# A change to a kernel

A Trainium2 kernel in raw Bass. Each change is traced through the code before it is run; then its result is given, and at the end why.

## The inputs

The reference program's inputs, by name, type and shape:

~~~text
x: float32 [8, 128, 256]
ctx_2048: float32 [8, 128, 256]
mask_Bx1x2048_fk1: float32 [8, 1, 256]
mask_BxS2_bk0: bool [8, 128]
L0_xattn_Wq: float32 [128, 128]
L0_xattn_bq: float32 [128]
L0_xattn_Wk: float32 [128, 128]
L0_xattn_bk: float32 [128]
L0_xattn_Wv: float32 [128, 128]
L0_xattn_bv: float32 [128]
L0_ffn_gate_w: float32 [256, 8]
L0_ffn_gate_b: float32 [8]
L0_ffn_w1: float32 [8, 256, 1024]
L0_ffn_b1: float32 [8, 1024]
L0_ffn_w2: float32 [8, 1024, 256]
L0_ffn_b2: float32 [8, 256]
L1_xattn_context_lens: int32 [1]
L1_xattn_Wq: float32 [256, 256]
L1_xattn_bq: float32 [256]
L1_xattn_gq: float32 [256]
L1_xattn_Wk: float32 [256, 256]
L1_xattn_bk: float32 [256]
L1_xattn_gk: float32 [256]
L1_xattn_Wv: float32 [256, 256]
L1_xattn_bv: float32 [256]
L1_xattn_Wk_img: float32 [256, 256]
L1_xattn_bk_img: float32 [256]
L1_xattn_gk_img: float32 [256]
L1_xattn_Wv_img: float32 [256, 256]
L1_xattn_bv_img: float32 [256]
L1_xattn_Wo: float32 [256, 256]
L1_xattn_bo: float32 [256]
L1_ffn_W1: float32 [1024, 256]
L1_ffn_b1: float32 [1024]
L1_ffn_W2: float32 [256, 1024]
L1_ffn_b2: float32 [256]
L1_ffn_s_act1: float32 [1]
L1_ffn_s_act2: float32 [1]
L2_xattn_Wq: float32 [256, 2048]
L2_xattn_Wk: float32 [256, 2048]
L2_xattn_Wv: float32 [256, 2048]
L2_xattn_Wo: float32 [2048, 256]
L2_ffn_W: float32 [256, 256]
L2_ffn_b: float32 [256]
L2_ffn_lora_A: float32 [8, 16, 256]
L2_ffn_lora_B: float32 [8, 256, 16]
L2_ffn_gate_w: float32 [8, 256]
L2_ffn_gate_b: float32 [8]
L3_ffn_attn_norm_w: float32 [256]
L3_ffn_q_w: float32 [2048, 256]
L3_ffn_k_w: float32 [512, 256]
L3_ffn_v_w: float32 [512, 256]
L3_ffn_o_w: float32 [256, 2048]
L3_ffn_q_norm_w: float32 [128]
L3_ffn_k_norm_w: float32 [128]
L3_ffn_ffn_norm_w: float32 [256]
L3_ffn_gate_w: float32 [8, 256]
L3_ffn_wg: float32 [8, 176, 256]
L3_ffn_wu: float32 [8, 176, 256]
L3_ffn_wd: float32 [8, 256, 176]
~~~

## The kernel

This version passes the check below. Parts that the changes do not touch are left out, as marked.

~~~python
from contextlib import ExitStack
import numpy as np
import concourse.bass as bass
from concourse import mybir
F32 = mybir.dt.float32
BF16 = mybir.dt.bfloat16
U8 = mybir.dt.uint8
U32 = mybir.dt.uint32
I32 = mybir.dt.int32
ALU = mybir.AluOpType
ACT = mybir.ActivationFunctionType
AX = mybir.AxisListType
B, T, D = 8, 128, 256
NT = B * T
KD = D // 128
# ... lines 16 to 19 left out
FC = F0 // 128
# ... lines 21 to 25 left out
LN_FIRST = B
class Arena:
    def __init__(self, base):
        self.base, self.at = base, 0
    def view(self, shape, dtype=F32):
        n = int(np.prod(shape[1:]))
        words = {F32: n, BF16: (n + 1) // 2, U8: (n + 3) // 4}[dtype]
        assert self.at + words <= self.base.shape[1], (self.at + words, self.base.shape)
        flat = self.base[0:shape[0], self.at:self.at + words]
        self.at += words
        if dtype != F32:
            flat = flat.bitcast(dtype)
        if len(shape) == 2:
            return flat
        names = "abcdef"[:len(shape) - 1]
        return flat.rearrange(f"p ({' '.join(names)}) -> p {' '.join(names)}",
                              **dict(zip(names, shape[1:])))
def rows(ap, n=128):
    return ap.broadcast_to([n, ap.shape[-1]])
def build(nc, x, ctx, ctxT, mask, maskT, kvmask, a_wqT, a_wkT, a_wvT, a_bq, a_bk, a_bv, a_sel,
# ... lines 46 to 50 left out
    with ex:
# ... lines 52 to 55 left out
        P = ex.enter_context(nc.psum_tensor("P", [128, 8, 512], F32))
        X = sb("X", [128, B, D])
        XN = sb("XN", [128, B, D])
        XNT = sb("XNT", [128, KD, NT + T])
        CX = sb("CX", [128, B, D])
        CT = sb("CT", [128, KD, NT + T])
        idf = sb("idf", [128, 128])
# ... lines 63 to 70 left out
        big2 = sb("big2", [128, 10240])
        big3 = sb("big3", [128, 10800])
# ... lines 73 to 76 left out
        ln_st, ln_mv, ln_ve, ln_rs, xn_ready = map(
            sem, ("ln_st", "ln_mv", "ln_ve", "ln_rs", "xn_ready"))
        tb_pe, tb_ev = sem("tb_pe"), sem("tb_ev")
# ... lines 80 to 93 left out
        def ln_apply(dve, call, u, b):
            dve.wait_ge(ln_rs, call + 1)
            dve.tensor_scalar(XN[:, b, :], X[:, b, :], lmv[:, u, 0:1], lrs[:, u, :],
                              ALU.subtract, ALU.mult).then_inc(xn_ready, 1)
        def ln_rsqrt(pool, call, u):
            pool.wait_ge(ln_ve, call + 1)
            pool.tensor_tensor(lrs[:, u, :], lve[:, u, :], mhalf[:, 0:1], ALU.pow).then_inc(ln_rs, 1)
        def transposes_pe(pe, s, src):
            for b in range(B):
                pe.wait_ge(xn_ready, B * s + b + 1)
                if B * (s - 1) + b >= 2:
                    pe.wait_ge(tb_ev, B * (s - 1) + b - 1)
                for k in range(KD):
                    t = pe.transpose(P[:, b % 2, k * 128:k * 128 + 128],
                                     src[:, b, k * 128:k * 128 + 128], idf[:, :])
                t.then_inc(tb_pe, 1)
        def transposes_act(act, s):
            for b in range(B):
                act.wait_ge(tb_pe, B * (s - 1) + b + 1)
                act.activation(XNT[:, :, b * T:b * T + T],
                               P[:, b % 2, 0:256].rearrange("p (k t) -> p k t", k=KD),
                               ACT.Copy).then_inc(tb_ev, 1)
        a2, a3 = Arena(big2), Arena(big3)
        third = Arena(big1)
        third.at = 8192
# ... lines 119 to 155 left out
        a_ldv, a_qb, a_ve, a_ab, a_free = map(sem, ("a_ldv", "a_qb", "a_ve", "a_ab", "a_free"))
        def s0_loads(sp):
# ... lines 158 to 165 left out
            sp.dma_start(idf[:, :], ident).then_inc(ld_id, 16)
# ... lines 167 to 217 left out
        def s0_pe(pe):
            def project(n):
                pe.wait_ge(xn_ready, n + 1)
# ... lines 221 to 402 left out
        def s0_act(act):
# ... lines 404 to 411 left out
            def values(n):
# ... lines 413 to 415 left out
                act.activation(Vt.rearrange("p c d -> p (c d)"), P[:, 6, 0:256], ACT.Copy).then_inc(a_ve, 1)
# ... lines 417 to 423 left out
            def take_sums(m):
# ... lines 425 to 427 left out
                act.activation(AB.rearrange("p s t -> p (s t)"), P[:, 4, :], ACT.Copy).then_inc(a_ab, 1)
# ... lines 429 to 546 left out
        (b_ld, b_lg, b_lgT, b_lt, b_LG, b_cT, b_cTs, b_up, b_h, b_dn, b_acc) = (
            sem("b_" + n) for n in "ld lg lgT lt LG cT cTs up h dn acc".split())
# ... lines 549 to 591 left out
        def logits_pe(pe, c, weights, loaded, pe_done, act_done, turned):
            pe.wait_ge(loaded[0], loaded[1])
            for t in range(2):
                pe.wait_ge(tb_ev, B * (c - 1) + 4 * t + 4)
# ... lines 596 to 603 left out
        def logits_act(act, pe_done, act_done):
            for t in range(2):
                act.wait_ge(pe_done, t + 1)
                act.activation(lgT[:, 512 * t:512 * t + 512], P[0:NE, 2 + t, :], ACT.Copy).then_inc(act_done, 1)
# ... lines 608 to 611 left out
        def s1_rows(sp):
            sp.wait_ge(b_ld, 80)
            for b in range(B):
                sp.wait_ge(xn_ready, B + b + 1)
                sp.dma_start(XD[128 * b:128 * b + 128, :], XN[:, b, :]).then_inc(b_xd, 16)
# ... lines 617 to 619 left out
        def s1_sp(sp):
            def weights1(j, e):
                sp.dma_start(w1x[j % 3], b_w1[bass.ds(e, 1)].rearrange("a p n -> p (a n)")).then_inc(b_w[j % 3], 16)
            def weights2(j, e):
                sp.dma_start(w2x[j % 3], b_w2[bass.ds(e, 1)].rearrange("a p (f d) -> p (a f) d", f=FC)).then_inc(
                    b_w[j % 3], 16)
            sp.wait_ge(b_pos, POS0 + 8)
            for j in range(NB):
                e = sp.value_load(eb[0:1, j:j + 1], min_val=0, max_val=NE - 1)
                if j >= 3:
                    sp.wait_ge(b_h, FC * (j - 2))
# ... lines 631 to 649 left out
        def s1_pe(pe):
# ... lines 651 to 684 left out
            def up(j):
                pe.wait_ge(b_w[j % 3], 32 * (j // 3) + 32)
                pe.wait_ge(b_xt, XT0 + j + 1)
                if j >= 2:
                    pe.wait_ge(b_h, FC * (j - 1))
# ... lines 690 to 695 left out
            def down(j):
                if j >= 2:
                    pe.wait_ge(b_y, Y0 + j - 1)
                for f in range(FC):
                    pe.wait_ge(b_h, FC * j + f + 1)
# ... lines 701 to 713 left out
        def s1_act(act):
# ... lines 715 to 721 left out
            for j in range(NB):
                for f in range(FC):
                    if f % 4 == 0:
                        act.wait_ge(b_up, FC * j + f + 4)
# ... lines 726 to 729 left out
        def s1_dve(dve):
# ... lines 731 to 795 left out
            def turned(j):
                dve.wait_ge(b_tr, TR0 + j + 1)
                if j >= 2:
                    dve.wait_ge(b_up, FC * (j - 1))
# ... lines 800 to 808 left out
        def first_half(dve, b):
            signal, at = b_ga[b // 2]
            dve.wait_ge(signal, at + 32)
# ... lines 812 to 855 left out
        def before(n, k=1, j=None):
# ... lines 857 to 862 left out
        ar3.at = 2304
# ... lines 864 to 871 left out
        d_hf = ar2.view([128, FC, T])
        d_hq = ar2.view([128, FC, T], BF16)
        d_tmp = ar2.view([128, D])
# ... lines 875 to 879 left out
        after = Arena(big3)
        after.at = ar3.at
# ... lines 882 to 884 left out
        d_w1q, d_w2q = low3.view([128, KD, F0], BF16), low3.view([128, FC, D], BF16)
        d_all = low3.view([128, 2 * 128])
        d_bt = [ar3.view([128, D]) for _ in range(3)] + [sm.view([128, D]) for _ in range(2)]
        d_b2b = d_bt[0]
        d_b1c = sm.view([128, FC])
        d_bs = [sm.view([128, FC]) for _ in range(4)]
        d_sc = sm.view([128, 16])
        d_am = sm.view([128, 2])
        SCRM = nc.dram_tensor("scr_m", (128, 2), F32, kind="Internal").ap()
        (d_ld, d_st, d_q, d_up, d_h, d_hs, d_hq_, d_dn, d_yb, d_acc) = (
            sem("d_" + n) for n in "ld st q up h hs hq dn yb acc".split())
        c_m = [sm.view([128, 8]) for _ in range(2)]
        c_sst, c_vet, c_rst = (sm.view([128, 2, 2]) for _ in range(3))
        (c_ld, c_pj, c_tr, c_s, c_t, c_pv, c_y, c_qkf, c_v, c_qkn, c_mx, c_PTv, c_rz, c_o, c_x, c_ss, c_qkT, c_exp,
# ... lines 899 to 909 stand in the diff
                             (cwo, c_wo.rearrange("(k p) n -> p k n", p=128)), (cbqk, rows(c_bqk)),
                             (cgqk, rows(c_gqk)), (cbv, rows(c_bv)), (cbo, rows(c_bo)), (hm, head16)):
                sp.dma_start(dst, src).then_inc(c_ld, 16)
            for dst, src in ((d_w1f, d_w1.rearrange("(k p) f -> p k f", p=128)),
                             (d_w2f, d_w2.rearrange("(f p) d -> p f d", p=128)), (d_b1c, d_b1), (d_b2b, rows(d_b2)),
                             (d_sc[:, 0:1], rows(d_s1)), (d_sc[:, 1:2], rows(d_s2))):
                sp.dma_start(dst, src).then_inc(d_ld, 16)
        D_READY = 43
        def prepare(dve, j):
            ts, tt = dve.tensor_scalar, dve.tensor_tensor
            w1, w2 = d_w1f.rearrange("p k f -> p (k f)"), d_w2f.rearrange("p f d -> p (f d)")
            q1, q2 = d_w1q.rearrange("p k f -> p (k f)"), d_w2q.rearrange("p f d -> p (f d)")
# ... lines 922 to 973 left out
            elif j == 18:
                signed(d_b1c, d_sc[:, 12:13], b1r, b1s, 25)
            elif j == 19:
                limit(d_b2b, d_sc[:, 11:12], b2a_, 30)
            elif j == 20:
                rounded(b2a_, b2r, b2m, 34)
            elif j == 21:
                signed(d_b2b, d_sc[:, 9:10], b2r, b2s, 39)
        QK_BANK, V_BANK = ([4 * (n == 1) + i for n in range(B)] for i in range(2))
        def s23_pe(pe):
            def project_context(n):
                if n >= 2:
# ... lines 986 to 992 stand in the diff
                                  stop=(k == KD - 1))
            def project_rows(n):
                pe.wait_ge(tb_ev, B + n + 1)
                for k in range(KD):
                    t = pe.matmul(P[:, QK_BANK[n], 0:D], XNT[:, k, n * T:n * T + T], cw[:, k, 0:D], start=(k == 0),
                                  stop=(k == KD - 1))
                t.then_inc(c_pj, 1)
            def turn_routed(b):
                pe.wait_ge(xn_ready, 2 * B + b + 1)
                if b > 0:
                    pe.wait_ge(tb_ev, B + b)
                for k in range(KD):
                    t = pe.transpose(P[:, 7, k * T:k * T + T], XN[:, b, k * 128:k * 128 + 128], idf[:, :])
                t.then_inc(tb_pe, 1)
# ... lines 1007 to 1011 left out
            def scores(h):
# ... lines 1013 to 1015 left out
                if h == 1:
                    pe.wait_ge(c_qkT, 2)
                    pe.wait_ge(c_v, 2)
# ... lines 1019 to 1032 left out
            def weigh(h):
# ... lines 1034 to 1036 left out
                pe.wait_ge(c_v, n + 1)
                if c == 0 and n > 0:
                    pe.wait_ge(c_x, n)
                for what in range(2):
                    for i in range(2):
                        for r in range(4):
                            j = 2 * r + i
                            t = pe.matmul(P[32 * r:32 * r + 32, 6, c * D + what * T:c * D + what * T + T],
                                          c_one[:, i, :] if what else c_vp[n % 3][:, 8 * c + j, :],
                                          c_pt[h % 2][:, j, :], start=(i == 0), stop=(i == 1))
                t.then_inc(c_pv, 1)
            def output(n):
                pe.wait_ge(c_o, 2 * n + 2)
# ... lines 1050 to 1079 stand in the diff
            project_context(1)
            turn_routed(0)
            for w in WINDOWS:
                k, odd = divmod(w, 2)
                if 0 <= w + 1 < HALVES:
                    scores(w + 1)
                if 0 <= w < HALVES:
                    turn_probs(w)
                if not odd:
                    if 0 <= k - 1 < B:
                        output(k - 1)
                    if 0 <= k - 3 < B:
                        down(k - 3)
                    if 2 <= k + 2 < B:
                        project_context(k + 2)
                        project_rows(k + 2)
                    elif k == -2:
# ... lines 1097 to 1103 stand in the diff
                        project_rows(1)
                if 0 <= k - 2 < B:
                    up(k - 2, odd)
                if 0 <= w < HALVES:
# ... lines 1108 to 1113 stand in the diff
                if h >= 2:
                    act.wait_ge(c_pv, h - 1)
                act.activation(c_pt[h % 2][:, 0:4, :].rearrange("p j t -> p (j t)"), P[:, 2 + 2 * (h % 2), :],
                               ACT.Copy).then_inc(c_PT, 1)
# ... lines 1118 to 1134 left out
            def copy_qk(n):
                act.wait_ge(c_tr, n + 1)
                if n >= 2:
# ... lines 1138 to 1153 stand in the diff
                act.wait_ge(tb_pe, B + b + 1)
                act.activation(XNT[:, :, b * T:b * T + T], P[:, 7, 0:D].rearrange("p (k t) -> p k t", k=KD),
                               ACT.Copy).then_inc(tb_ev, 1)
            act.wait_ge(d_st, D_READY)
            copy_routed(0)
            for w in WINDOWS:
                k, odd = divmod(w, 2)
                if 0 <= w < HALVES:
                    copy_probs(w)
                if 0 <= w + 1 < HALVES:
                    exps(w + 1)
                if not odd:
                    if 0 <= k + 2 < B:
# ... lines 1167 to 1179 stand in the diff
                if n > 0:
                    dve.wait_ge(c_ss, n)
                    dve.wait_ge(c_qkn, n)
                dve.tensor_tensor(c_qk.rearrange("p a d -> p (a d)"), P[:, QK_BANK[n], :], cbqk, ALU.add).then_inc(c_qkf, 1)
            def values(n):
# ... lines 1185 to 1190 left out
                t.then_inc(c_v, 1)
# ... lines 1192 to 1200 left out
            def maxima(h):
# ... lines 1202 to 1204 left out
                bank = 2 + 2 * (h % 2)
# ... lines 1206 to 1213 left out
            def divide(h):
# ... lines 1215 to 1224 left out
            def apply(what, n):
                i = LN23[what, n]
                ln_apply(dve, LN_FIRST + 2 * B + i, i % 2, n)
            def add(n):
                dve.wait_ge(c_y, n + 1)
                dve.wait_ge(c_cb, n + 2)
                dve.tensor_tensor(X[:, n, :], X[:, n, :], P[:, 6, 0:D], ALU.add).then_inc(c_x, 1)
                moments("attend", n, (c_x, n + 1))
            def quantise(n, i):
                h = d_hf[:, 4 * i:4 * i + 4, :].rearrange("p f t -> p (f t)")
                dve.wait_ge(d_h, 2 * n + i + 1)
                dve.tensor_scalar(h, h, 15.0, ROUND, ALU.min, ALU.add).then_inc(d_hs, 1)
                dve.wait_ge(d_hs, 2 * n + i + 1)
                if n > 0:
                    dve.wait_ge(d_dn, n)
                dve.tensor_scalar(d_hq[:, 4 * i:4 * i + 4, :].rearrange("p f t -> p (f t)"), h, ROUND, None,
                                  ALU.subtract).then_inc(d_hq_, 1)
            def feed(n):
# ... lines 1243 to 1249 stand in the diff
                moments("feed", n, (d_acc, n + 1))
            first_half(dve, 0)
# ... lines 1252 to 1255 left out
            for w in WINDOWS:
                k, odd = divmod(w, 2)
                if 0 <= w - 1 < HALVES:
                    divide(w - 1)
                if 0 <= w + 1 < HALVES:
# ... lines 1261 to 1263 left out
                if not odd:
# ... lines 1265 to 1268 left out
                    if 0 <= k - 1 < B:
                        apply("attend", k - 1)
                    if 0 <= k - 3 < B:
                        apply("feed", k - 3)
# ... lines 1273 to 1275 left out
                else:
                    if 0 <= k + 2 < B:
                        normalise(k + 2)
                    if 0 <= k - 2 < B:
                        quantise(k - 2, 0)
# ... lines 1281 to 1286 stand in the diff
                if n >= 2:
                    pool.wait_ge(c_qkn, n - 1)
# ... lines 1289 to 1300 left out
            def bias(n):
# ... lines 1302 to 1308 stand in the diff
                pool.wait_ge(d_q, 3 * n + 2)
                if n >= 2:
                    pool.wait_ge(d_up, 2 * n - 2)
                pool.tensor_scalar(d_xq[n % 2], d_xt, ROUND, None, ALU.subtract).then_inc(d_q, 1)
            def routed(b):
                ln_rsqrt(pool, LN_FIRST + B + b, b % 2)
# ... lines 1315 to 1326 left out
            for w in WINDOWS:
# ... lines 1328 to 1330 left out
                if not odd:
                    if 0 <= k - 1 < B:
                        ln_rsqrt(pool, LN_FIRST + 2 * B + LN23["attend", k - 1], LN23["attend", k - 1] % 2)
                    if 0 <= k - 3 < B:
                        ln_rsqrt(pool, LN_FIRST + 2 * B + LN23["feed", k - 3], LN23["feed", k - 3] % 2)
# ... lines 1336 to 1339 left out
                else:
                    if 0 <= k < B:
                        bias(k)
                    if 0 <= k + 2 < B:
# ... lines 1344 to 1356 stand in the diff
        SCALE = float(HD ** -0.5)
        NF = D + 128 + NE
        f_ws = fr2.view([128, KD, NF])
        f_lbs = fr2.view([128, D])
        f_bs = fr2.view([128, NF])
        f_XA, f_xc, f_xaT = (fr2.view([128, 128]) for _ in range(3))
        f_tmp = fr2.view([128, D])
        (f_ld, f_pj, f_one, f_x1, f_g, f_ex, f_c, f_t, f_T, f_y, f_x2) = (
            sem("f_" + n) for n in "ld pj one x1 g ex c t T y x2".split())
        m_u8 = fr2.view([128, NT], U8)
        m_mul = fr2.view([128, NT])
# ... lines 1368 to 1376 left out
        h_an, h_fn = fr2.view([128, D]), fr2.view([128, D])
        h_qw, h_kw, h_c, h_sn, h_ca = (fr2.view([128, 128]) for _ in range(5))
        h_Cq, h_Sq, h_Ck, h_Sk = (fr2.view([128, 128]) for _ in range(4))
        h_cm = fr2.view([128, 4, T], BF16)
        H2 = [fr2.view([128, D]) for _ in range(2)]
        h_hh = fr2.view([128, D])
# ... lines 1383 to 1390 stand in the diff
        h_mx, h_bi, h_z, h_r = ([sm.view([128, 4]) for _ in range(2)] for _ in range(4))
        h_ys, h_yv, h_yr = (sm.view([128, 1]) for _ in range(3))
        NM = 4 * B
# ... lines 1394 to 1396 left out
        (h_tab, h_h2, h_r1, h_qrd, h_k1, h_k2, h_krd, h_vs, h_max, h_bias, h_rz, h_pn, h_oT, h_hid, h_x,
         i_LG, i_a, i_acc) = dve_again = (
            a_zero, a_one, a_max, a_m, a_x, a_mp, a_mtc, a_exs, a_free, a_rz, a_o, a_tmq, c_qkf, c_v, c_qkn,
            c_rz, c_mx, c_PTv)
        h_qss, h_kss, h_qT, h_kT, h_exp, h_PT, h_yss, i_lgT, i_sl, h_s0 = act_again = (
            a_e, c_ss, c_qkT, c_exp, c_PT, d_h, b_lgT, b_cTs, b_h, a_ab)
# ... lines 1403 to 1409 stand in the diff
        def row_at(G, first):
# ... lines 1411 to 1413 left out
        for G in range(4, 2 * NM + 8):
            for what, first in (("full", 5), ("lora", 8), ("memory", 11), ("out", NM + 5)):
                if row_at(G, first) is not None:
                    ENDS.append((what, row_at(G, first)))
            for what, first in (("full", 4), ("lora", 7), ("memory", 10)):
                if row_at(G, first) is not None:
                    MEANS.append((what, row_at(G, first)))
# ... lines 1421 to 1423 left out
        XN_AT = {what: 5 * B + i + 1 for i, what in enumerate(ENDS)}
        LN_AT = {what: i for i, what in enumerate(MEANS)}
        TB_AT = {what: 4 * B + i + 1 for i, what in enumerate(TURNS)}
        def s4_sp(sp):
            sp.wait_ge(xn_ready, 3 * B)
            for w, src in enumerate((e_wq, e_wk)):
# ... lines 1430 to 1432 left out
            for g in range(4):
                sp.dma_start(e_wvs[:, g], e_wv.rearrange("(k p) n -> p k n", p=128)[:, :, 512 * g:512 * g + 512]
# ... lines 1435 to 1444 stand in the diff
            wq = h_wq.rearrange("(k p) n -> p k n", p=128)
# ... lines 1446 to 1455 left out
            sp.wait_ge(e_qk, NM)
# ... lines 1457 to 1463 stand in the diff
                    pe.wait_ge(e_qkT, m)
                for j in range(4):
                    for k in range(KD):
                        pe.matmul(P[:, 0, j * T:j * T + T], e_wqk[:, g, 0, k, j * 128:j * 128 + 128],
                                  XNT[:, k, b * T:b * T + T], start=(k == 0), stop=(k == KD - 1))
# ... lines 1469 to 1490 left out
            def turn_probs4(m):
# ... lines 1492 to 1494 left out
                for j in range(4):
                    t = pe.transpose(P[:, 5, j * T:j * T + T], e_p[m % 2][:, j, :], idf[:, :])
                t.then_inc(e_t, 1)
            def weigh4(m):
                pe.wait_ge(e_PT, m + 1)
                pe.wait_ge(e_vs, m + 1)
                for j in range(4):
                    t = pe.matmul(P[:, 5, j * T:j * T + T], e_V[m % 2][:, j * 128:j * 128 + 128], e_pt[:, j, :],
                                  start=True, stop=True)
                t.then_inc(e_pv, 1)
# ... lines 1505 to 1510 stand in the diff
                    t = pe.matmul(P[:, 7, 0:D], e_o[:, j, :], e_wos[:, 4 * g + j, :], start=(g == 0 and j == 0),
# ... lines 1512 to 1514 left out
            def turn_rows(what, b, src):
                for k in range(KD):
                    t = pe.transpose(P[:, 6, k * T:k * T + T], src[:, k * 128:k * 128 + 128], idf[:, :])
                t.then_inc(tb_pe, 1)
            def first(G):
                b = row_at(G, 12)
                if b is not None:
                    pe.wait_ge(h_h2, b + 1)
                    pe.wait_ge(f_x2, min(b + 2, B))
                    turn_rows("grouped", b, H2[b % 2])
            def second(G):
                if row_at(G, 5) is not None:
                    b = row_at(G, 5)
# ... lines 1528 to 1533 stand in the diff
                    pe.wait_ge(f_c, b + 1)
                    if b > 0:
                        pe.wait_ge(m_x, b)
                    pe.transpose(P[:, 6, 0:128], f_xc, idf[:, :]).then_inc(f_t, 1)
                elif row_at(G, 8) is not None:
                    b = row_at(G, 8)
                    pe.wait_ge(xn_ready, XN_AT["lora", b])
                    pe.wait_ge(tb_ev, TB_AT["memory", b] - 1)
                    turn_rows("memory", b, XN[:, b, :])
                elif row_at(G, 10) is not None:
# ... lines 1544 to 1546 left out
                    pe.transpose(P[:, 6, 0:T], m_t, idf[:, :]).then_inc(m_tr, 1)
            def third(G):
                if row_at(G, 5) is not None:
                    b = row_at(G, 5)
                    pe.wait_ge(tb_ev, TB_AT["lora", b])
# ... lines 1552 to 1561 left out
                elif row_at(G, 8) is not None:
                    b = row_at(G, 8)
                    pe.wait_ge(tb_ev, TB_AT["memory", b])
# ... lines 1565 to 1572 left out
            def keys(b):
                if b > 0:
                    pe.wait_ge(h_vs, b)
                pe.wait_ge(tb_ev, TB_AT["grouped", b])
# ... lines 1577 to 1586 left out
            def queries(m):
# ... lines 1588 to 1591 left out
                if g == 0:
                    pe.wait_ge(tb_ev, TB_AT["grouped", b])
# ... lines 1594 to 1609 left out
            def scores(m):
                bank = 4 - 2 * (m % 2)
# ... lines 1612 to 1626 left out
            def weigh(m):
# ... lines 1628 to 1630 left out
                pe.matmul(P[:, 5, :], h_V[m // 4 % 2][:, 128 * (m % 4):128 * (m % 4) + 128],
                          h_pts.rearrange("p j t -> p (j t)"), start=True, stop=True).then_inc(h_pv, 1)
            def output(m):
# ... lines 1634 to 1637 left out
                for j in range(4):
                    t = pe.matmul(P[:, 7, 0:D], h_o[:, j, :], h_wos[:, 4 * g + j, :], start=(g == 0 and j == 0),
# ... lines 1640 to 1652 stand in the diff
                if m == CLEAR:
                    again(pe, pe_again)
# ... lines 1655 to 1667 left out
                if m == LAST:
                    turn_keys(0)
                    pe.wait_ge(e_exp, NM - 1)
# ... lines 1671 to 1676 stand in the diff
                    values4(m + 1)
# ... lines 1678 to 1683 stand in the diff
            scores(0)
            turn_queries(1)
            pe.wait_ge(h_ld2, 64)
            queries(2)
            for m in range(NM):
# ... lines 1689 to 1704 left out
                if m > 0:
                    output(m - 1)
# ... lines 1707 to 1712 left out
                if b + 1 < B and g == 3:
                    values(b + 1)
# ... lines 1715 to 1721 stand in the diff
                    act.wait_ge(e_s, m)
                act.activation(e_q.rearrange("p j t -> p (j t)"), P[:, 0, :], ACT.Copy)
                act.activation(e_k.rearrange("p j t -> p (j t)"), P[:, 1, :], ACT.Copy).then_inc(e_qkT, 1)
            def exps4(m):
# ... lines 1726 to 1728 left out
                for j in range(4):
                    t = act.activation(e_p[m % 2][:, j, :], P[:, 3 + m % 2, j * T:j * T + T], ACT.Exp,
                                       bias=e_bi[m % 2][:, j:j + 1], scale=SCALE, accum_out=e_z[m % 2][:, j:j + 1])
                t.then_inc(e_exp, 1)
            def copy_probs4(m):
# ... lines 1734 to 1736 left out
                act.activation(e_pt.rearrange("p j t -> p (j t)"), P[:, 5, :], ACT.Copy).then_inc(e_PT, 1)
            def copy_rows(what, b):
                act.wait_ge(tb_pe, TB_AT[what, b])
                act.activation(XNT[:, :, b * T:b * T + T], P[:, 6, 0:D].rearrange("p (k t) -> p k t", k=KD),
                               ACT.Copy).then_inc(tb_ev, 1)
# ... lines 1742 to 1748 left out
            def first(G):
# ... lines 1750 to 1755 left out
                if row_at(G, 11) is not None:
                    b = row_at(G, 11)
                    act.wait_ge(xn_ready, XN_AT["memory", b])
                    if b >= 2:
                        act.wait_ge(tb_pe, TB_AT["grouped", b - 2])
                    act.activation(H2[b % 2], XN[:, b, :], ACT.Square, accum_out=h_ss[:, b:b + 1]).then_inc(h_s0, 1)
            def second(G):
                if row_at(G, 5) is not None:
                    copy_rows("lora", row_at(G, 5))
                elif row_at(G, 7) is not None:
# ... lines 1766 to 1769 left out
                    act.activation(f_xaT, P[:, 6, 0:128], ACT.Copy).then_inc(f_T, 1)
                elif row_at(G, 8) is not None:
                    copy_rows("memory", row_at(G, 8))
                elif row_at(G, 10) is not None:
# ... lines 1774 to 1777 left out
                    act.activation(m_pt, P[:, 6, 0:T], ACT.Copy).then_inc(m_T, 1)
# ... lines 1779 to 1796 left out
            def copy_keys(b):
                act.wait_ge(h_kt, b + 1)
                act.activation(h_kTs.rearrange("p j t -> p (j t)"), P[:, 1, :], ACT.Copy).then_inc(h_kT, 1)
            def copy_queries(m):
                act.wait_ge(h_qt, m + 1)
                act.activation(h_qTs.rearrange("p j t -> p (j t)"), P[:, 3, :], ACT.Copy).then_inc(h_qT, 1)
            def exps(m):
# ... lines 1804 to 1806 left out
                for j in range(4):
                    t = act.activation(h_pr[m % 2][:, j, :], P[:, 4 - 2 * (m % 2), j * T:j * T + T], ACT.Exp,
# ... lines 1809 to 1811 left out
            def copy_probs(m):
# ... lines 1813 to 1815 left out
                act.activation(h_pts.rearrange("p j t -> p (j t)"), P[:, 5, :], ACT.Copy).then_inc(h_PT, 1)
            def out_squares(b):
                act.wait_ge(h_hid, b + 1)
# ... lines 1819 to 1826 stand in the diff
                if m == CLEAR:
# ... lines 1828 to 1838 left out
                if m == LAST:
                    copy_keys(0)
# ... lines 1841 to 1846 stand in the diff
            for m in range(NM):
# ... lines 1848 to 1861 left out
                    key_squares(b + 1)
# ... lines 1863 to 1869 stand in the diff
                    dve.wait_ge(e_pv, m - 1)
                dve.tensor_copy(e_V[m % 2], P[:, 2, :]).then_inc(e_vs, 1)
# ... lines 1872 to 1885 left out
            def copy_out4(m):
                dve.wait_ge(e_pv, m + 1)
                dve.tensor_copy(e_o.rearrange("p j t -> p (j t)"), P[:, 5, :]).then_inc(e_oT, 1)
# ... lines 1889 to 2011 left out
            def rotate_queries(m):
# ... lines 2013 to 2020 left out
                dve.tensor_tensor(h_qr[m % 2], h_t1, h_t2, ALU.add).then_inc(h_qrd, 1)
            def rotate_keys(b):
# ... lines 2023 to 2027 left out
                dve.tensor_tensor(h_t1, h_t1, h_t2, ALU.add).then_inc(h_k2, 1)
# ... lines 2029 to 2046 left out
            def divide(m):
# ... lines 2048 to 2055 left out
            def hidden(b):
# ... lines 2057 to 2059 left out
                dve.tensor_tensor(h_hh, P[:, 7, 0:D], XN[:, b, :], ALU.add).then_inc(h_hid, 1)
                dve.wait_ge(h_hid, b + 1)
                dve.tensor_tensor(X[:, b, :], X[:, b, :], h_hh, ALU.add).then_inc(h_x, 1)
            def normalise(b):
# ... lines 2064 to 2070 stand in the diff
                if m == CLEAR:
                    again(dve, dve_again)
                if m > 0:
                    copy_out4(m - 1)
# ... lines 2075 to 2084 stand in the diff
                middle(m)
                if m == LAST - 1:
# ... lines 2087 to 2094 left out
            divide(0)
# ... lines 2096 to 2181 left out
        ir1.at = 10240
# ... lines 2183 to 2185 left out
        ir3.at = NT
# ... lines 2187 to 2203 left out
        def s8_pe(pe):
            transposes_pe(pe, 8, XN)
            logits_pe(pe, 8, i_gs, (i_ld, 16), i_lg, i_lgT, i_lt)
            def up(r, q, u):
# ... lines 2208 to 2216 left out
            def down(r, q):
# ... lines 2218 to 2315 left out
            s8_pool(pool)
        @block.scalar
# ... lines 2318 to 2325 stand in the diff
            dve.wait_ge(a_msk, 32)
            ln_stats(dve, 0, 0, 0)
# ... lines 2328 to 2337 left out
            dve.memset(XNT[:, :, NT:], 0.0)
            dve.memset(CT[:, :, NT:], 0.0)
            dve.wait_ge(ld_id, 16)
# ... lines 2341 to 2355 stand in the diff
    dh = np.arange(128).reshape(16, 8).T.reshape(-1)
# ... lines 2357 to 2421 left out
~~~

## The check

Each version is built for the chip and then run in the instruction-level simulator with its race detector on. The run must end, and the outputs must be finite and agree with the reference within bounds. A version can fail by a data race, a semaphore race, a deadlock, NaN or inf, wrong values, a read of memory that it has not written, or a refusal by the build. The simulator fills memory that was never written with NaN and refuses most reads of bytes that still belong to an earlier tile. The race detector takes semaphore waits and drains, with what follows from them, as order. Queue order serves between TensorE's matmuls and transposes, except in the row-tile case below; on another engine it does not order a compute instruction's write after an earlier compute instruction's read, whatever the distance. It also counts as data races, when nothing orders them, two engines on one PSUM bank and 32-partition quadrant, reads included; two matmuls from different row tiles of one tiling mode into one bank and quadrant; and two Pool instructions in which different Q7 cores both read or both write the same 16 partitions, the cores being counted from each operand's start partition. A wait on an engine's compute instruction covers its earlier compute instructions. Most reads of SBUF or PSUM bytes last written under another tensor's name are refused, padding included.

## Change 1, to the kernel above

~~~diff
--- before.py
+++ after.py
@@ -899,11 +899,19 @@
          c_PT, c_cb, c_ve, c_rs, c_kbd) = (
             sem("c_" + n) for n in ("ld pj tr s t pv y qkf v qkn mx PTv rz o x ss qkT exp PT cb ve rs kbd").split())
         HALVES = 2 * B
-        WINDOWS = range(-4, 2 * B + 5)
+        WINDOWS = range(-4, 2 * B)
         ORDER = [("attend", 0), ("attend", 1)]
         for m in range(B):
             ORDER += [("attend", m + 2)] * (m + 2 < B) + [("feed", m)]
         LN23 = {what: i for i, what in enumerate(ORDER)}
+        FED = 6
+        TURNS23 = []
+        TURNED = {}
+        for k in range(B + 1):
+            TURNS23 += [("attend", k - 1)] * (0 <= k - 1 < B) + [("feed", k - 3)] * (0 <= k - 3 < FED)
+            TURNED[k] = 2 * B + len(TURNS23)
+        TB23 = {what: 2 * B + i + 1 for i, what in enumerate(TURNS23)}
+        FEED_BANK = [7] * FED + [6] * (B - FED)
         def s2_sp(sp):
             sp.wait_ge(xn_ready, 2 * B)
             for dst, src in ((cw, c_w.rearrange("(k p) n -> p k n", p=128)),
@@ -986,7 +994,7 @@
                     pe.wait_ge(c_qkT, n)
                     pe.wait_ge(c_v, n)
                 if n >= 4:
-                    pe.wait_ge(tb_ev, 2 * B + n - 3)
+                    pe.wait_ge(tb_ev, TURNED[n - 3])
                 for w, dst in ((1, P[:, QK_BANK[n], D:2 * D]), (2, P[:, V_BANK[n], 0:D])):
                     for k in range(KD):
                         pe.matmul(dst, CT[:, k, n * T:n * T + T], cw[:, k, w * D:w * D + D], start=(k == 0),
@@ -1050,30 +1058,38 @@
                 for k in range(KD):
                     t = pe.matmul(P[:, 6, 0:D], c_OT[:, k, :], cwo[:, k, :], start=(k == 0), stop=(k == KD - 1))
                 t.then_inc(c_y, 1)
-            def turn_rows(n):
-                pe.wait_ge(xn_ready, 3 * B + LN23["attend", n] + 1)
-                pe.wait_ge(c_v, min(n + 4, B))
-                pe.wait_ge(tb_ev, 2 * B + n)
-                for k in range(KD):
-                    t = pe.transpose(P[:, 1, k * T:k * T + T], XN[:, n, k * 128:k * 128 + 128], idf[:, :])
-                t.then_inc(tb_pe, 1)
+            def turn_rows(k, bank):
+                turns = [what for what in (("attend", k - 1), ("feed", k - 3)) if what in TB23]
+                pe.wait_ge(tb_ev, TURNED[k - 1])
+                pe.wait_ge(xn_ready, 3 * B + max(LN23[what] for what in turns) + 1)
+                if bank == 1:
+                    pe.wait_ge(c_v, min(k + 3, B))
+                else:
+                    pe.wait_ge(d_yb, FED)
+                for i, (what, n) in enumerate(turns):
+                    for j in range(KD):
+                        t = pe.transpose(P[:, bank, i * D + j * T:i * D + j * T + T], XN[:, n, j * 128:j * 128 + 128],
+                                         idf[:, :])
+                    t.then_inc(tb_pe, 1)
             def up(n, i):
                 if i == 0:
                     pe.wait_ge(d_q, 3 * n + 3)
-                    if n > 0:
+                    if n == FED:
+                        pe.wait_ge(c_x, B)
+                    elif n > 0:
                         pe.wait_ge(d_yb, n)
                 else:
                     pe.wait_ge(d_h, 2 * n + 1)
                 for f in range(4):
                     for k in range(KD):
-                        t = pe.matmul(P[:, 7, f * T:f * T + T],
+                        t = pe.matmul(P[:, FEED_BANK[n], f * T:f * T + T],
                                       d_w1q[:, k, 512 * i + 128 * f:512 * i + 128 * f + 128], d_xq[n % 2][:, k, :],
                                       start=(k == 0), stop=(k == KD - 1))
                 t.then_inc(d_up, 1)
             def down(n):
                 pe.wait_ge(d_hq_, 2 * n + 2)
                 for f in range(FC):
-                    t = pe.matmul(P[:, 7, 0:D], d_hq[:, f, :], d_w2q[:, f, :], start=(f == 0), stop=(f == FC - 1))
+                    t = pe.matmul(P[:, FEED_BANK[n], 0:D], d_hq[:, f, :], d_w2q[:, f, :], start=(f == 0), stop=(f == FC - 1))
                 t.then_inc(d_dn, 1)
             pe.wait_ge(c_ld, 112)
             project_context(0)
@@ -1097,7 +1113,7 @@
                         project_rows(0)
                 else:
                     if 0 <= k - 1 < B:
-                        turn_rows(k - 1)
+                        turn_rows(k, 1)
                     if 0 <= k + 2 < B:
                         turn(k + 2)
                     if k == -2:
@@ -1108,6 +1124,7 @@
                     weigh(w)
                 if 1 <= w + 5 < B:
                     turn_routed(w + 5)
+            return output, turn_rows, up, down
         def s23_act(act):
             def copy_probs(h):
                 act.wait_ge(c_t, h + 1)
@@ -1138,16 +1155,19 @@
                     act.wait_ge(c_s, 2 * n - 2)
                     act.wait_ge(c_kbd, 2 * n - 2)
                 act.activation(c_qT[n % 2].rearrange("p j t -> p (j t)"), P[:, QK_BANK[n], :], ACT.Copy).then_inc(c_qkT, 1)
-            def copy_rows(n):
-                act.wait_ge(tb_pe, 2 * B + n + 1)
-                act.activation(XNT[:, :, n * T:n * T + T], P[:, 1, 0:D].rearrange("p (k t) -> p k t", k=KD),
-                               ACT.Copy).then_inc(tb_ev, 1)
+            def copy_rows(k, bank):
+                for i, (what, n) in enumerate((("attend", k - 1), ("feed", k - 3))):
+                    if (what, n) in TB23:
+                        act.wait_ge(tb_pe, TB23[what, n])
+                        act.activation(XNT[:, :, n * T:n * T + T],
+                                       P[:, bank, i * D:i * D + D].rearrange("p (k t) -> p k t", k=KD),
+                                       ACT.Copy).then_inc(tb_ev, 1)
             def relu(n, i):
                 act.wait_ge(d_up, 2 * n + i + 1)
                 if n > 0:
                     act.wait_ge(d_hq_, 2 * n - 1 + i)
                 for f in range(4):
-                    t = act.activation(d_hf[:, 4 * i + f, :], P[:, 7, f * T:f * T + T], ACT.Relu,
+                    t = act.activation(d_hf[:, 4 * i + f, :], P[:, FEED_BANK[n], f * T:f * T + T], ACT.Relu,
                                        bias=d_b1c[:, 4 * i + f:4 * i + f + 1], scale=d_sc[:, 12:13])
                 t.then_inc(d_h, 1)
             def copy_routed(b):
@@ -1167,13 +1187,14 @@
                         squares(k + 2)
                 else:
                     if 0 <= k - 1 < B:
-                        copy_rows(k - 1)
+                        copy_rows(k, 1)
                     if 0 <= k + 2 < B:
                         copy_qk(k + 2)
                 if 0 <= k - 2 < B:
                     relu(k - 2, odd)
                 if 1 <= w + 5 < B:
                     copy_routed(w + 5)
+            return copy_rows, relu
         def s23_dve(dve):
             def bias(n):
                 dve.wait_ge(c_pj, n + 1)
@@ -1243,7 +1264,7 @@
                 dve.wait_ge(d_dn, n + 1)
                 if n > 0:
                     dve.wait_ge(d_acc, n)
-                dve.scalar_tensor_tensor(out=d_tmp, in0=P[:, 7, 0:D], scalar=d_sc[:, 9:10], in1=d_b2b, op0=ALU.mult,
+                dve.scalar_tensor_tensor(out=d_tmp, in0=P[:, FEED_BANK[n], 0:D], scalar=d_sc[:, 9:10], in1=d_b2b, op0=ALU.mult,
                                          op1=ALU.add).then_inc(d_yb, 1)
                 dve.wait_ge(d_yb, n + 1)
                 dve.tensor_tensor(X[:, n, :], X[:, n, :], d_tmp, ALU.add).then_inc(d_acc, 1)
@@ -1281,6 +1302,7 @@
                         quantise(k - 2, 1)
                 if 2 <= w + 6 < B:
                     routed_row(dve, w + 6)
+            return divide, add, quantise, feed, apply
         def s23_pool(pool):
             def rms(n):
                 pool.wait_ge(c_ss, n + 1)
@@ -1302,7 +1324,7 @@
                 pool.wait_ge(xn_ready, 2 * B + n + 1)
                 pool.tensor_tensor(X[:, n, :], X[:, n, :], cbo, ALU.add).then_inc(c_cb, 1)
             def quantise(n):
-                pool.wait_ge(tb_ev, 2 * B + n + 1)
+                pool.wait_ge(tb_ev, TB23["attend", n])
                 pool.tensor_scalar(d_xt, XNT[:, :, n * T:n * T + T], d_sc[:, 6:7], 7.0, ALU.mult, ALU.min).then_inc(d_q, 1)
                 pool.wait_ge(d_q, 3 * n + 1)
                 pool.tensor_scalar(d_xt, d_xt, -8.0, ROUND, ALU.max, ALU.add).then_inc(d_q, 1)
@@ -1344,13 +1366,20 @@
                         diagonal(k + 2)
                     if 0 <= k - 1 < B:
                         quantise(k - 1)
+            for what in (("attend", B - 1), ("feed", B - 3)):
+                ln_rsqrt(pool, LN_FIRST + 2 * B + LN23[what], LN23[what] % 2)
+            quantise(B - 1)
+            for what in (("feed", B - 2), ("feed", B - 1)):
+                ln_rsqrt(pool, LN_FIRST + 2 * B + LN23[what], LN23[what] % 2)
         e_wqk = big1[:, 0:8192].rearrange("p (g w k n) -> p g w k n", g=4, w=2, k=KD)
         e_wvs = big1[:, 8192:12288].rearrange("p (g k n) -> p g k n", g=4, k=KD)
         e_wos = big1[:, 12288:16384].rearrange("p (h d) -> p h d", h=H)
-        er3, fr2 = Arena(big3), Arena(big2)
-        e_q, e_k, e_pt, e_o = (er3.view([128, 4, T]) for _ in range(4))
-        e_p = [er3.view([128, 4, T]) for _ in range(2)]
-        e_V = [er3.view([128, 512]) for _ in range(2)]
+        fr2 = Arena(big2)
+        def heads3(at):
+            return big3[:, at:at + 512].rearrange("p (j t) -> p j t", j=4)
+        e_q, e_k, e_pt, e_o = map(heads3, (2304, 2816, 5888, 6400))
+        e_p = [heads3(4352), heads3(4864)]
+        e_V = [big3[:, 3328:3840], big3[:, 6912:7424]]
         e_mx, e_bi, e_z, e_r = ([sm.view([128, 4]) for _ in range(2)] for _ in range(4))
         (e_ld, e_s, e_qk, e_v, e_t, e_pv, e_y, e_qkT, e_exp, e_PT, e_max, e_bias, e_rz, e_pn, e_vs, e_oT, e_x) = (
             sem("e_" + n) for n in "ld s qk v t pv y qkT exp PT max bias rz pn vs oT x".split())
@@ -1383,8 +1412,9 @@
         h_V = [fr2.view([128, 512]) for _ in range(2)]
         h_qr = [fr2.view([128, 4, T]) for _ in range(2)]
         h_o = fr2.view([128, 4, T])
-        h_qTs, h_kr, h_kTs, h_pts, h_t1, h_t2, h_jq, h_jk = (er3.view([128, 4, T]) for _ in range(8))
-        h_pr = [er3.view([128, 4, T]) for _ in range(2)]
+        h_qTs, h_kr, h_kTs, h_pts, h_t1, h_t2, h_jq, h_jk = map(
+            heads3, (0, 512, 1024, 1536, 7424, 7936, 8448, 8960))
+        h_pr = [heads3(9472), heads3(9984)]
         h_ss, h_sv, h_sr = (sm.view([128, B]) for _ in range(3))
         h_qs, h_qv, h_rq = (sm.view([128, 4, 4]) for _ in range(3))
         h_ks, h_kv, h_rk = (sm.view([128, 4]) for _ in range(3))
@@ -1403,7 +1433,7 @@
         h_v0, h_r0, h_qve, h_rqs, h_kve, h_rks, h_yve, h_yrs, i_cc = pool_again = (
             a_qkf, a_vp, a_p, a_parts, a_cc, c_cb, c_ve, c_rs, a_rt)
         h_ld, h_ld2, h_lt, i_ld, i_z = map(sem, ("h_ld", "h_ld2", "h_lt", "i_ld", "i_z"))
-        CLEAR = 3
+        CLEAR = 6
         def again(eng, sems):
             for s in sems:
                 eng.sem_clear(s)
@@ -1435,10 +1465,11 @@
                              ).then_inc(e_ld, 16)
             sp.dma_start(e_wos, e_wo.rearrange("(h p) d -> p h d", p=128)).then_inc(e_ld, 16)
         def s57_sp(sp):
-            sp.wait_ge(xn_ready, 5 * B)
+            sp.wait_ge(xn_ready, 3 * B + LN23["attend", B - 1] + 1)
             for dst, src in ((f_ws, f_w.rearrange("(k p) n -> p k n", p=128)), (f_lbs, f_lb), (f_bs, rows(f_bias))):
                 sp.dma_start(dst, src).then_inc(f_ld, 16)
             sp.dma_start(m_u8, rows(kvmask)).then_inc(m_ld, 16)
+            sp.wait_ge(xn_ready, 5 * B)
             for dst, src in ((h_an, rows(h_norm)), (h_fn, rows(i_norm)), (h_qw, rows(h_qn)), (h_kw, rows(h_kn)),
                              (h_c, h_cos), (h_sn, h_sin), (h_ca, causal)):
                 sp.dma_start(dst, src).then_inc(h_lt, 16)
@@ -1457,7 +1488,8 @@
             sp.dma_start(h_wos[:, 0:8], wo[:, 0:8]).then_inc(h_ld2, 16)
             sp.wait_ge(e_v, NM - 2)
             sp.dma_start(h_wos[:, 8:16], wo[:, 8:16]).then_inc(h_ld2, 16)
-        def s47_pe(pe):
+        def s47_pe(pe, last_rows):
+            output2, turn_rows23, up3, down3 = last_rows
             def queries4(m):
                 b, g = divmod(m, 4)
                 if m > 0:
@@ -1505,6 +1537,8 @@
             def output4(m):
                 b, g = divmod(m, 4)
                 pe.wait_ge(e_oT, m + 1)
+                if m == 0:
+                    pe.wait_ge(tb_ev, TURNED[B])
                 if g == 0 and b > 0:
                     pe.wait_ge(e_x, b)
                 for j in range(4):
@@ -1528,6 +1562,8 @@
                     pe.wait_ge(xn_ready, XN_AT["full", b])
                     if b > 0:
                         pe.wait_ge(m_a, b)
+                    else:
+                        pe.wait_ge(tb_ev, 4 * B)
                     turn_rows("lora", b, XN[:, b, :])
                 elif row_at(G, 7) is not None:
                     b = row_at(G, 7)
@@ -1640,13 +1676,23 @@
                                   stop=(g == 3 and j == 3))
                 if g == 3:
                     t.then_inc(h_y, 1)
-            transposes_pe(pe, 4, XN)
+            def turn_fed():
+                pe.wait_ge(d_yb, B)
+                pe.wait_ge(xn_ready, 5 * B)
+                for i in range(B - FED):
+                    for k in range(KD):
+                        t = pe.transpose(P[:, 6, i * D + k * T:i * D + k * T + T], XN[:, FED + i, k * 128:k * 128 + 128],
+                                         idf[:, :])
+                    t.then_inc(tb_pe, 1)
             pe.wait_ge(e_ld, 208)
-            pe.wait_ge(tb_ev, 4 * B)
+            pe.wait_ge(tb_ev, TURNED[B - 1])
             queries4(0)
             keys4(0)
+            output2(B - 1)
             values4(0)
+            down3(B - 3)
             scores4(0)
+            up3(B - 2, 0)
             queries4(1)
             keys4(1)
             for m in range(NM):
@@ -1671,6 +1717,14 @@
                     turn_queries(0)
                     queries(1)
                 second(m)
+                if m == 0:
+                    turn_rows23(B, 7)
+                if m == 1:
+                    down3(B - 2)
+                if m == 2:
+                    up3(B - 1, 1)
+                if m == 3:
+                    down3(B - 1)
                 if m > 0:
                     output4(m - 1)
                 if m + 1 < NM:
@@ -1678,6 +1732,10 @@
                 if m == LAST:
                     values(0)
                 third(m)
+                if m < 2:
+                    up3(B - 2 + m, 1 - m)
+                if m == 4:
+                    turn_fed()
                 weigh4(m)
             pe.wait_ge(e_exp, NM)
             pe.wait_ge(h_tab, 2)
@@ -1715,7 +1773,8 @@
                 third(NM + m)
                 weigh(m)
             output(NM - 1)
-        def s47_act(act):
+        def s47_act(act, last_rows):
+            copy_rows23, relu = last_rows
             def copy_qk4(m):
                 act.wait_ge(e_qk, m + 1)
                 if m > 0:
@@ -1819,8 +1878,8 @@
                 act.wait_ge(h_kss, min(b + 2, B))
                 act.activation(h_jk[:, 0:2, :].rearrange("p j t -> p (j t)"), h_hh, ACT.Square,
                                accum_out=h_ys).then_inc(h_yss, 1)
-            transposes_act(act, 4)
             copy_qk4(0)
+            relu(B - 2, 0)
             copy_qk4(1)
             exps4(0)
             for m in range(NM):
@@ -1841,6 +1900,17 @@
                     copy_queries(0)
                     query_squares(1)
                 second(m)
+                if m == 0:
+                    copy_rows23(B, 7)
+                    relu(B - 2, 1)
+                if m in (1, 2):
+                    relu(B - 1, m - 1)
+                if m == 4:
+                    for i in range(B - FED):
+                        act.wait_ge(tb_pe, 4 * B - 1 + i)
+                        act.activation(XNT[:, :, (FED + i) * T:(FED + i) * T + T],
+                                       P[:, 6, i * D:i * D + D].rearrange("p (k t) -> p k t", k=KD),
+                                       ACT.Copy).then_inc(tb_ev, 1)
             exps(0)
             copy_queries(1)
             query_squares(2)
@@ -1863,7 +1933,8 @@
                 if b + 1 < B and g == 2:
                     copy_keys(b + 1)
             out_squares(B - 1)
-        def s47_dve(dve):
+        def s47_dve(dve, last_rows):
+            divide2, add2, quantise, feed, apply = last_rows
             def copy_values4(m):
                 dve.wait_ge(e_v, m + 1)
                 if m >= 2:
@@ -2064,7 +2135,12 @@
                 dve.wait_ge(h_yrs, b + 1)
                 dve.scalar_tensor_tensor(out=XN[:, b, :], in0=h_hh, scalar=h_yr, in1=h_fn, op0=ALU.mult,
                                          op1=ALU.mult).then_inc(xn_ready, 1)
+            divide2(HALVES - 1)
+            add2(B - 1)
             copy_values4(0)
+            feed(B - 3)
+            apply("attend", B - 1)
+            apply("feed", B - 3)
             maxima4(0)
             divide4(0)
             for m in range(NM):
@@ -2075,10 +2151,18 @@
                 if m + 1 < NM:
                     maxima4(m + 1)
                 early(m)
+                if m in (2, 4):
+                    apply("feed", B - 3 + m // 2)
                 if m + 1 < NM:
                     divide4(m + 1)
+                if m in (1, 3):
+                    feed(B - 2 + m // 2)
+                if m + 1 < NM:
                     copy_values4(m + 1)
-                if m == 2:
+                if m in (0, 2):
+                    for i in range(2):
+                        quantise(B - 2 + m // 2, i)
+                if m == 5:
                     masks()
                 if m == CLEAR + 3:
                     tables()
@@ -2318,8 +2402,7 @@
         def _(act):
             s0_act(act)
             s1_act(act)
-            s23_act(act)
-            s47_act(act)
+            s47_act(act, s23_act(act))
             s8_act(act)
         @block.vector
         def _(dve):
@@ -2341,15 +2424,13 @@
             dve.tensor_copy(idb[:, :], idf[:, :]).then_inc(cst_v, 1)
             s0_dve(dve)
             s1_dve(dve)
-            s23_dve(dve)
-            s47_dve(dve)
+            s47_dve(dve, s23_dve(dve))
             s8_dve(dve)
         @block.tensor
         def _(pe):
             s0_pe(pe)
             s1_pe(pe)
-            s23_pe(pe)
-            s47_pe(pe)
+            s47_pe(pe, s23_pe(pe))
             s8_pe(pe)
 def _layout(i):
     c = np.ascontiguousarray
~~~

### Trace

1. The diff, in order.
- WINDOWS shrinks from range(-4, 21) to range(-4, 16). New names are FED = 6, TURNS23, TURNED, TB23 and FEED_BANK = [7]*6 + [6]*2.
- project_context(n>=4) waits tb_ev TURNED[n-3].
- turn_rows(k, bank) turns attend k-1 and feed k-3 into halves of one bank. up and down use FEED_BANK, and up(6) waits c_x.
- copy_rows(k, bank), relu and feed read the new banks. s23_pe, s23_act and s23_dve return helpers. Pool quantise waits TB23, and the pool gets a tail.
- e_* and h_* buffers move to fixed offsets in big3. CLEAR goes 3→6. The s57 f_* loads start earlier.
- output4(0), second("lora", 0), turn_fed and the s47 prologues and loops take over the tail of stages 2 and 3. masks moves to m=5.

2. Counts. k=1 gives attend0 and k=2 gives attend1. k=3 gives attend2, feed0. k=8 gives attend7, feed5. TURNED is 16, 17, 18, 20, 22, 24, 26, 28, 30 for k=0..8. turn_fed adds two, reaching 32 = 4B. Act waits `4 * B - 1 + i` = 31, 32, which are the tb_pe values after each turn_fed pair. The totals agree with TB_AT, which starts from 4B.

3. Does project_context still find bank 1 free? At k=2 it handles n=4 and waits TURNED[1]=17, the copy from window 3. At k=5, n=7, it waits TURNED[4]=22, both copies from window 9. In the other direction, turn_rows waits c_v min(k+3, 8), the value read of project k+2. Reuse between calls is ordered.

4. What happens inside one call of turn_rows? Take k=3, bank 1. PE waits tb_ev 18, xn_ready 24+3+1=28 and c_v 6. Then:
- i=0 transposes XN[:, 2] into P[:, 1, 0:256], and `t.then_inc(tb_pe, 1)` brings tb_pe to 19.
- i=1 transposes XN[:, 0] into P[:, 1, 256:512], bringing tb_pe to 20.
There is no wait between i=0 and i=1; all waits stand above the `for i, (what, n)` loop.

5. The reader. copy_rows(3, 1) does `act.wait_ge(tb_pe, TB23[what, n])`, which is 19 for attend2, then reads `P[:, bank, i * D:i * D + D]` = P[:, 1, 0:256]. It needs only the first pair of transposes. PE is then free to write P[:, 1, 256:512]. Both touch bank 1 in all four quadrants. The columns are disjoint, but the Trainium skill's PSUM page counts collisions by bank and 32-partition quadrant, not by address, and the check says the same.

6. Can anything else order the pair? To order the read before the write, PE would need tb_ev 19 before its second pair; it has only tb_ev 18. To order the write before the read, Act would need tb_pe 20; it has 19. Act's earlier waits concern instructions PE issued before turn_rows. Nothing else lies between the two on either engine. So the pair is unordered on every schedule. It recurs at k=4..7 in bank 1, and in turn_rows23(8, 7) in bank 7.

7. turn_fed has the same shape: i=0 raises tb_pe to 31, i=1 writes P[:, 6, 256:512] at once, while Act's read of P[:, 6, 0:256] waits only for 31.

8. Does the passing code already do this elsewhere, making the reading of the rule suspect? weigh uses bank 6 in halves by c, with divide reading on the Vector engine. The waits at lines 1034-1036 are left out, so that comparison cannot be made. turn_routed, which is printed, waits `tb_ev, B + b` before each next pair into bank 7; old turn_rows waited `tb_ev, 2 * B + n`. The change keeps such a wait only once per call.

9. Deadlock in the moved tail? PE: queries4(0), keys4(0), output2(7) (c_o 16, from divide2(15)), values4(0), down3(5) (d_hq_ 12, from window 15), scores4(0), up3(6,0) (c_x 8, from add2(7)). Vector: divide2, add2, copy_values4(0), feed(5), two applies. Act: copy_qk4(0), relu(6,0), copy_qk4(1), exps4(0). Each producer stands ahead. At m=0, up3(6,1) waits d_h 13, relu(6,1) waits d_up 14, and quantise(6) ends the Vector's m=0. At m=1, down3(6) waits d_hq_ 14, feed(6) waits d_dn 7, and up3(7,0) waits d_yb 7. At m=2, up3(7,1) and relu(7,1), then quantise(7). At m=3, down3(7), feed(7). At m=4, apply feed 7 brings xn_ready to 40, which turn_fed awaits. No cycle shows, though early(4), ahead of that apply, is left out.

10. Banks in the tail. Bank 6: up3(6,0) waits c_x 8, so add2's read is over; up3(7,0) waits d_yb 7; turn_fed waits d_yb 8; the lora turn waits tb_ev 32. Bank 7: turn_rows23 waits d_yb 6, output4(0) waits tb_ev 30. Bank 1: keys4(0) follows tb_ev 28. These are ordered apart from the faults in steps 4 and 7.

11. XNT rows. Feed n overwrites attend n after pool quantise(n), since feed's norm follows d_dn, d_up and d_q. queries4 for b=6 is m=24, after the wait for 4B at m=5. Closed.

12. Memory in big3 and big2. low3 takes 1024+1024+256 = 2304 words, and e_q begins at 2304, so the quantised weights survive. The positions of c_* and d_xq lie in lines left out, as do those that f_* overlays; nothing is concluded there.

13. Clears. d_h is last raised by relu(7,1) at m=2 and waited by quantise at m=2; Act clears at m=6, after several handshakes. c_cb is waited by add2 in the prologue, and the pool passes feed 7's norm before its s47 part. No fault seen.

14. Weighing. The tail's counts and order hold as far as printed. The paired transposes share a bank with a copy that is released after the first pair, with no ordering either way. That is met first in window 7 (k=3), before any moved tail work, and is certain on every schedule. The forecast is a data race by PSUM bank conflict between PE's second pair and Act's first copy.

Verdict before the run: it fails with a data race (chance of passing: 5 in 100).

### Result

The version failed with a data race.

~~~text
PsumBankConflict: PSUM bank conflict (core 0): Activation READ(P) and the earlier PE WRITE(P) both use PSUM bank 1, partitions 0-31, and nothing orders them: the earlier instruction is PE instruction #1826 and engine Activation is only synchronized with PE instructions through #1824.
Prior Instruction I-10660 :  PE Matmult out=[dt.float32@P_set+896:[[4096, 128], [1, 128]]] in=[dt.float32@idf_set:[[128, 128], [1, 128]], dt.float32@XN_set+128:[[2048, 128], [1, 128]]] start_tensor_calc=True stop_tensor_calc=True is_transpose=True tile_size=(128, 128) tile_position=(0, 0)  update:S[tb_pe]++1
Current Instruction I-2793 : ACT Activation wait:S[tb_pe]>=19 out=[dt.float32@XNT_set+256:[[2304, 128], [1152, 2], [1, 128]]] in=[dt.float32@P_set+512:[[4096, 128], [1, 256]], 0, 1, 0] func=ActivationFunctionType.Copy  update:S[tb_ev]++1
~~~

## Trying a fix

Steps 4 to 6 found it: PE #1826 writes `P_set+896`, feed 0's half, while Activation, at `tb_pe>=19`, covers only #1824 and reads `P_set+512`. Each copy must wait for its call's last transpose, `TURNED[k]`; step 7's twin needs `4 * B`. PE needs no new wait.

~~~diff
--- before.py
+++ after.py
@@ -1159,5 +1159,5 @@
                 for i, (what, n) in enumerate((("attend", k - 1), ("feed", k - 3))):
                     if (what, n) in TB23:
-                        act.wait_ge(tb_pe, TB23[what, n])
+                        act.wait_ge(tb_pe, TURNED[k])
                         act.activation(XNT[:, :, n * T:n * T + T],
                                        P[:, bank, i * D:i * D + D].rearrange("p (k t) -> p k t", k=KD),
@@ -1908,5 +1908,5 @@
                 if m == 4:
                     for i in range(B - FED):
-                        act.wait_ge(tb_pe, 4 * B - 1 + i)
+                        act.wait_ge(tb_pe, 4 * B)
                         act.activation(XNT[:, :, (FED + i) * T:(FED + i) * T + T],
                                        P[:, 6, i * D:i * D + D].rearrange("p (k t) -> p k t", k=KD),
~~~

Both copies now follow both transpose groups: `TURNED[3]` is 20, `TURNED[8]` is 30, and `turn_fed` ends at 32. PE issues each call's groups with no wait between them, so the later count adds no cycle, and its next call still waits for both copies. The remaining risk is a second fault hidden behind window 7, chiefly in the moved tail or in the `big2` and `big3` overlays on left-out lines. Passing is likelier than not. Chance of passing: 77 in 100.

The patched version passed the check.

Both pairs must now be finished before either copy starts, and the run shows no fault behind them in the simulator; the patched version was not run on a chip. It cures the fault and keeps the paired turns, giving up the overlap of the first copy with the second pair, which one shared bank does not allow. The second copy's wait repeats the first. The later count is not the only order that serves: a wait on PE for the first copy's `tb_ev`, placed before the second pair, would also separate the two accesses. The `4 * B` hunk was not tested alone.

## Why change 1 failed

The rule that decides the case is that PSUM conflicts count by bank and 32-partition quadrant, so disjoint columns do not help. It comes from the check and from the Trainium skill's PSUM page.

The old kernel turned one pair per call, behind `pe.wait_ge(tb_ev, 2 * B + n)`, so the count that released the copy was also the last write of that call.

A chip could be harmed too (not run): the PSUM page measured PE writes against ScalarE reads in one bank and quadrant raising `PSUM_COLLISION`, with mostly wrong data read.

The trace in hindsight. The trace's forecast of a data race was right, and steps 4 to 6 decided it; they hold. The second fault of the same shape, in step 7, was not reached by the failing run; the patched version waits for 32 there. Its passing run also shows no fault where steps 9 to 13 looked, as far as the simulator goes. Step 8's remark on `divide`, step 11's placing of the 4B wait at m=5 (the body of `row_at`) and step 12's start of `low3` rested on left-out lines.

To carry over. When a change packs two producer groups into one PSUM bank with an increment after each, check that the reader on another engine waits for the last group's count, or that the producer waits for the first group's read before it writes the second group, since disjoint columns in one bank and quadrant still conflict.
